# Reordering the Pool engine's work in the attention phase: result sums, residual add, payload copy and row scatter

A Trainium2 kernel in raw Bass, reviewed for correctness before it was run.

## The reference

~~~python
import numpy as np
import jax
import jax.numpy as jnp
def _softmax(x, axis=-1):
    return jax.nn.softmax(x, axis=axis)
def _gelu(x):
    return jax.nn.gelu(x, approximate=True)
def _silu(x):
    return jax.nn.silu(x)
def _sigmoid(x):
    return jax.nn.sigmoid(x)
def _layernorm(x, axis=-1, eps=1e-05):
    m = jnp.mean(x, axis=axis, keepdims=True)
    v = jnp.var(x, axis=axis, keepdims=True)
    return (x - m) / jnp.sqrt(v + eps)
def _scatter_add(tgt, idx, src, axis=0):
    return tgt.at[idx].add(src)
def _segment_sum(src, seg, n):
    return jax.ops.segment_sum(src, seg, n)
kernel_name = 'mk_macaron_d1_jaxref_r8_d97eaf'
def setup_inputs(seed: int=0):
    np.random.seed(seed)
    _w = jnp.asarray
    def _L0_attn_setup():
        import jax, jax.numpy as jnp
        import numpy as np
        HIDDEN = 128
        TILE = 128
        key = jax.random.key(seed)
        ks = jax.random.split(key, 9)
        B, S, D = (2, 512, HIDDEN)
        s = 1.0 / np.sqrt(D)
        return {'batch': jax.random.normal(ks[0], (B, S, D), jnp.float32), 'Wq': jax.random.normal(ks[1], (D, D), jnp.float32) * s, 'bq': jax.random.normal(ks[2], (D,), jnp.float32) * 0.01, 'Wk': jax.random.normal(ks[3], (D, D), jnp.float32) * s, 'bk': jax.random.normal(ks[4], (D,), jnp.float32) * 0.01, 'Wv': jax.random.normal(ks[5], (D, D), jnp.float32) * s, 'bv': jax.random.normal(ks[6], (D,), jnp.float32) * 0.01, 'Wo': jax.random.normal(ks[7], (D, D), jnp.float32) * s, 'bo': jax.random.normal(ks[8], (D,), jnp.float32) * 0.01}
    _L0_attn_in = _L0_attn_setup()
    def _L0_ffn_setup():
        import jax, jax.numpy as jnp
        import numpy as np
        TOP_K = 2
        E = 8
        D = 128
        F = 256
        B, S = (2, 128)
        key = jax.random.key(seed)
        ks = jax.random.split(key, 8)
        sc = 0.02
        return {'x_bsD': jax.random.normal(ks[0], (B, S, D), dtype=jnp.float32), 'router_DE': jax.random.normal(ks[1], (D, E), dtype=jnp.float32) * sc, 'w_in_shared_FD': jax.random.normal(ks[2], (F, D), dtype=jnp.float32) * sc, 'w_out_shared_DF': jax.random.normal(ks[3], (D, F), dtype=jnp.float32) * sc, 'w_swiglu_FD': jax.random.normal(ks[4], (F, D), dtype=jnp.float32) * sc, 'w_in_eDF': jax.random.normal(ks[5], (E, D, F), dtype=jnp.float32) * sc, 'w_swiglu_eDF': jax.random.normal(ks[6], (E, D, F), dtype=jnp.float32) * sc, 'w_out_eFD': jax.random.normal(ks[7], (E, F, D), dtype=jnp.float32) * sc}
    _L0_ffn_in = _L0_ffn_setup()
    _d = {'L0_attn_batch': _L0_attn_in['batch'], 'L0_attn_Wq': _L0_attn_in['Wq'], 'L0_attn_bq': _L0_attn_in['bq'], 'L0_attn_Wk': _L0_attn_in['Wk'], 'L0_attn_bk': _L0_attn_in['bk'], 'L0_attn_Wv': _L0_attn_in['Wv'], 'L0_attn_bv': _L0_attn_in['bv'], 'L0_attn_Wo': _L0_attn_in['Wo'], 'L0_attn_bo': _L0_attn_in['bo'], 'L0_ffn_router_DE': _L0_ffn_in['router_DE'], 'L0_ffn_w_in_shared_FD': _L0_ffn_in['w_in_shared_FD'], 'L0_ffn_w_out_shared_DF': _L0_ffn_in['w_out_shared_DF'], 'L0_ffn_w_swiglu_FD': _L0_ffn_in['w_swiglu_FD'], 'L0_ffn_w_in_eDF': _L0_ffn_in['w_in_eDF'], 'L0_ffn_w_swiglu_eDF': _L0_ffn_in['w_swiglu_eDF'], 'L0_ffn_w_out_eFD': _L0_ffn_in['w_out_eFD']}
    _x0 = _d['L0_attn_batch']
    _d['L0_attn_batch'] = jax.random.normal(jax.random.fold_in(jax.random.key(seed), 1), (16, 512, 128), dtype=_x0.dtype)
    del _x0
    return _d
def reference(L0_attn_batch, L0_attn_Wq, L0_attn_bq, L0_attn_Wk, L0_attn_bk, L0_attn_Wv, L0_attn_bv, L0_attn_Wo, L0_attn_bo, L0_ffn_router_DE, L0_ffn_w_in_shared_FD, L0_ffn_w_out_shared_DF, L0_ffn_w_swiglu_FD, L0_ffn_w_in_eDF, L0_ffn_w_swiglu_eDF, L0_ffn_w_out_eFD):
    def _L0_attn_ref(batch, Wq, bq, Wk, bk, Wv, bv, Wo, bo):
        import jax, jax.numpy as jnp
        import numpy as np
        HIDDEN = 128
        TILE = 128
        B, S, D = batch.shape
        scale = 1.0 / np.sqrt(D)
        T = S // TILE
        q = batch @ Wq.T + bq
        k = batch @ Wk.T + bk
        v = batch @ Wv.T + bv
        k_t = k.reshape(B, T, TILE, D)
        v_t = v.reshape(B, T, TILE, D)
        scores = jnp.einsum('bqd,btkd->btqk', q, k_t) * scale
        w = jax.nn.softmax(scores, axis=-1)
        out = jnp.einsum('btqk,btkd->bqd', w, v_t)
        norm = w.sum(axis=-1).sum(axis=1)[..., None]
        out = out / (norm + 1e-06)
        return out @ Wo.T + bo
    def _L0_ffn_ref(x_bsD, router_DE, w_in_shared_FD, w_out_shared_DF, w_swiglu_FD, w_in_eDF, w_swiglu_eDF, w_out_eFD):
        import jax, jax.numpy as jnp
        import numpy as np
        TOP_K = 2
        E = 8
        D = 128
        F = 256
        B, S = (2, 128)
        b, s, d = x_bsD.shape
        x_aD = x_bsD.reshape(-1, d)
        a = x_aD.shape[0]
        scores_aE = x_aD @ router_DE
        topv_aK, topi_aK = jax.lax.top_k(scores_aE, TOP_K)
        masked_aE = jnp.full_like(scores_aE, -jnp.inf)
        masked_aE = masked_aE.at[jnp.arange(a)[:, None], topi_aK].set(topv_aK)
        gates_Ea = jax.nn.sigmoid(masked_aE.astype(jnp.float32)).astype(x_aD.dtype).T
        routed_in_EaD = x_aD[None, :, :] * gates_Ea[:, :, None]
        routed_in_EaD = jax.lax.stop_gradient(routed_in_EaD)
        mid_EaF = jnp.einsum('ead,edf->eaf', routed_in_EaD, w_in_eDF)
        sw_EaF = jnp.einsum('ead,edf->eaf', routed_in_EaD, w_swiglu_eDF)
        h_EaF = jax.nn.silu(mid_EaF) * sw_EaF
        out_EaD = jnp.einsum('eaf,efd->ead', h_EaF, w_out_eFD)
        shared_aF = jax.nn.silu(x_aD @ w_in_shared_FD.T) * (x_aD @ w_swiglu_FD.T)
        shared_out_aD = jax.lax.stop_gradient(shared_aF @ w_out_shared_DF.T)
        out_aD = shared_out_aD + jnp.sum(out_EaD, axis=0)
        return out_aD.reshape(b, s, d)
    x = L0_attn_batch
    x = x + 0.5 * _L0_ffn_ref(_layernorm(x, axis=-1), L0_ffn_router_DE, L0_ffn_w_in_shared_FD, L0_ffn_w_out_shared_DF, L0_ffn_w_swiglu_FD, L0_ffn_w_in_eDF, L0_ffn_w_swiglu_eDF, L0_ffn_w_out_eFD)
    x = x + _L0_attn_ref(_layernorm(x, axis=-1), L0_attn_Wq, L0_attn_bq, L0_attn_Wk, L0_attn_bk, L0_attn_Wv, L0_attn_bv, L0_attn_Wo, L0_attn_bo)
    x = x + 0.5 * _L0_ffn_ref(_layernorm(x, axis=-1), L0_ffn_router_DE, L0_ffn_w_in_shared_FD, L0_ffn_w_out_shared_DF, L0_ffn_w_swiglu_FD, L0_ffn_w_in_eDF, L0_ffn_w_swiglu_eDF, L0_ffn_w_out_eFD)
    return x
_drawn_inputs = setup_inputs
def setup_inputs(seed=0):
    import zlib
    import numpy as np
    out = dict(_drawn_inputs(seed))
    spreads = {}
    factors = {'L0_attn_bq': 8.0,
     'L0_attn_bk': 8.0,
     'L0_attn_bv': 5.242,
     'L0_attn_bo': 5.433,
     'L0_ffn_router_DE': 8.0,
     'L0_ffn_w_in_shared_FD': 6.836,
     'L0_ffn_w_out_shared_DF': 6.76,
     'L0_ffn_w_swiglu_FD': 6.826,
     'L0_ffn_w_in_eDF': 8.0,
     'L0_ffn_w_swiglu_eDF': 8.0,
     'L0_ffn_w_out_eFD': 8.0}
    for name, (base, spread) in spreads.items():
        noise = np.random.default_rng([zlib.crc32(name.encode()), seed]).standard_normal(out[name].shape)
        drawn = base * np.exp(spread * noise) if base else spread * noise
        out[name] = jnp.asarray(drawn.astype(out[name].dtype))
    for name, factor in factors.items():
        out[name] = (out[name] * factor).astype(out[name].dtype)
    return out
~~~

## The kernel before

This version passed the check below.

Parts that the change does not touch are left out, as marked.

~~~python
from contextlib import ExitStack
import concourse.bass as bass
from concourse import mybir
F32 = mybir.dt.float32
F32R = mybir.dt.float32r
BF16 = mybir.dt.bfloat16
I32 = mybir.dt.int32
U32 = mybir.dt.uint32
ACT = mybir.ActivationFunctionType
ALU = mybir.AluOpType
AXX = mybir.AxisListType.X
P = 128
BT = 4
TOPK = 2
EPS = 1e-5
ds = bass.ds
class Steps:
    def __init__(self, eng, sem, n=0):
        self.eng, self.sem, self.n = eng, sem, n
    def did(self, ins):
        ins.then_inc(self.sem, 1)
        self.n += 1
# ... lines 23 to 27 left out
def macaron(nc, batch, wq, bq, wk, bk, wv, bv, wo, bo, router, w_in_sh, w_out_sh, w_sw_sh,
            w_in_e, w_sw_e, w_out_e, out):
    B, S, D = batch.shape
    E, _, F = w_in_e.shape
    N = B * S
    T = N // P
    NB = T // BT
    W = BT * P
    G = S // P
    FC = F // P
    assert D == P and S == W and FC == 2 and E == 8
    CAP = N + P
    SLOTS = 8
    NT = -(-(TOPK * T + E - 1) // SLOTS) * SLOTS
    NW = NT // SLOTS
    DUMMY = 8
    assert NT - TOPK * T <= DUMMY
    AT_DEST, AT_GATE = D, D + 1
    ROW = D + 2
    PADS = TOPK * N
    SCALE = float(D) ** -0.5
    SENT = BT * TOPK * 16
    RB = 4
    AB = 3
    YBUFS = 4
    EARLY = 0
    GROUPS = [(0, 1), (1, 4), (4, 8), (8, 12), (12, 16)]
    LAST_OF = {hi - 1: g for g, (lo, hi) in enumerate(GROUPS)}
    FIRST_OF = {lo: g for g, (lo, hi) in enumerate(GROUPS)}
    x_t = batch.rearrange("b (j p) d -> p (b j) d", p=P)
    out_t = out.rearrange("b (j p) d -> p (b j) d", p=P)
    pairs = nc.dram_tensor("pairs", [E * CAP + DUMMY * P, ROW], F32).ap()
    results = nc.dram_tensor("results", [PADS + (E + DUMMY) * P, D], F32).ap()
    results_t = results[0:PADS, :].rearrange("(k t p) d -> p k t d", k=TOPK, p=P)
    with ExitStack() as ctx:
        def sb(name, shape, dt=F32, mem=ctx):
            return mem.enter_context(nc.sbuf_tensor(name, shape, dt))
        def sem(name):
            return ctx.enter_context(nc.semaphore(name))
        def sems(name, n):
            return [sem(f"{name}{i}") for i in range(n)]
        bank = [ctx.enter_context(nc.psum_tensor(f"bank{i}", [P, 512], F32)) for i in range(8)]
        X = sb("X", [P, T, D])
        XTR = sb("XTR", [P, N])
        WEH = sb("WEH", [P, E * 2 * F], F32R)
        WEL = sb("WEL", [P, E * 2 * F], F32R)
        WOE = sb("WOE", [P, E * FC * D])
        SHH = sb("SHH", [P, 2 * F], F32R)
        SHL = sb("SHL", [P, 2 * F], F32R)
        WOS = sb("WOS", [P, FC, D])
        WT = sb("WT", [P, 3, D])
        RT = sb("RT", [P, E])
# ... lines 80 to 88 left out
        next_row = sb("next_row", [P, E])
        dest = sb("dest", [P, TOPK, T], I32)
        pad_rows = sb("pad_rows", [P, E, ROW])
        pad_at = sb("pad_at", [1, E], I32)
# ... lines 93 to 107 left out
        SC = sb("SC", [P, BT, E])
        TOP = sb("TOP", [P, 2, BT, 8])
        TOPI = sb("TOPI", [P, BT, 8], U32)
        TNH = sb("TNH", [P, 2, BT, TOPK])
        HOT = sb("HOT", [P, BT, TOPK, E])
        HOTB = sb("HOTB", [P, BT, E], BF16)
        RANK = sb("RANK", [P, BT, E])
        PICK = sb("PICK", [P, BT, TOPK, E])
        POS = sb("POS", [P, RB, BT, TOPK], U32)
# ... lines 117 to 119 left out
        k = dict((n, sem(n)) for n in (
            "router_loaded weights_loaded small_loaded bias_loaded prep_turned prep_split prep_folded prep_done consts "
            "table_done pads_written padded "
            "std1 stats1 normed xt_turned xt_copied xt_split scored topped gate_raw gated picked ranked "
            "rank_taken pay1 placed up0 up1 silu0 silu1 hid0 hid1 down shared_added xt_high weights_high "
            "xs_turned xs_high xs_low e_up e_silu e_hid e_turned e_copied e_down e_out "
            "summed a_added a_stats a_log a_rstd a_shift a_normed a_turned a_copied q_made k_made v_made "
# ... lines 127 to 130 left out
        scattered1 = sems("scattered1_", RB)
        scattered2 = sems("scattered2_", AB)
        xs_loaded = sems("xs_loaded", SLOTS)
        y_sent = sems("y_sent", SLOTS)
# ... lines 135 to 144 left out
        def x_tile(b, j):
            return X[:, BT * b + j:BT * b + j + 1, :]
        def chunk(ap, j):
            return ap[:, j * P:(j + 1) * P]
        vec_at = [0]
        def pe_rank(pe, n, to):
# ... lines 151 to 181 left out
        def dve_pick(dve, st, n):
# ... lines 183 to 187 left out
            st.did(dve.tensor_tensor(HOT[:, :, :, :],
                                     TOPI[:, :, 0:TOPK].unsqueeze(3).to_broadcast([P, BT, TOPK, E]),
                                     expert_no[:, :].unsqueeze(1).unsqueeze(1).to_broadcast([P, BT, TOPK, E]),
                                     ALU.is_equal))
            st.settle()
            dve.tensor_tensor(HOTB[:, :, :], HOT[:, :, 0, :], HOT[:, :, 1, :], ALU.add).then_inc(k["picked"], 1)
        def dve_place(dve, st, n, buf, ranks):
# ... lines 195 to 200 left out
            st.did(dve.tensor_tensor(PICK[:, :, :, :], HOT[:, :, :, :],
                                     RANK[:, :, :].unsqueeze(2).to_broadcast([P, BT, TOPK, E]), ALU.mult))
            st.settle()
            with nc.allow_low_precision(reason="row numbers: whole, below 2^24"):
                dve.tensor_reduce(POS[:, buf, :, :], PICK[:, :, :, :], AXX, ALU.add).then_inc(k["placed"], 1)
        def pool_scatter(pool, n, buf, pay, sent):
            pool.wait_ge(k["pay1"], n + 1)
            pool.wait_ge(k["gated"], n + 1)
            pool.wait_ge(k["placed"], n + 1)
            for j in range(BT):
                for c in range(TOPK):
                    pool.indirect_dma_start(pairs, bass.IndirectOffsetOnAxis(ap=POS[:, buf, j, c:c + 1], axis=0),
                                            pay[:, c, j, :], None).then_inc(sent, 16)
        def dve_table(dve, st, ffn):
            dve.wait_ge(k["rank_taken"], NB * (ffn + 1))
# ... lines 216 to 218 left out
            st.settle()
            st.did(dve.tensor_scalar(tcnt_i[:, 0, :], cnt, float(P - 1), None, ALU.add))
            st.settle()
            st.did(dve.tensor_scalar(tcnt_i[:, 1, :], tcnt_i[:, 0, :], 7, None, ALU.arith_shift_right))
            st.settle()
            st.did(dve.tensor_copy(tiles, tcnt_i[:, 1, :]))
# ... lines 225 to 236 left out
            st.did(dve.tensor_tensor(tbl, tbl, tiles.unsqueeze(1).to_broadcast([1, NT, E]), ALU.mult))
            st.did(dve.tensor_scalar(expert_of[:, :], ex, float(E - 1), None, ALU.min))
            st.settle()
            st.did(dve.tensor_reduce(gone, tbl, AXX, ALU.add))
# ... lines 241 to 244 left out
            st.did(dve.tensor_tensor(row, tile_no[:, :], gone, ALU.subtract))
            st.did(dve.tensor_scalar(ex, ex, float(CAP), None, ALU.mult))
            st.did(dve.tensor_reduce(words_f[:, :], expert_of[:, :].rearrange("a (r u) -> a r u", u=SLOTS), AXX, ALU.add))
            st.settle()
# ... lines 249 to 253 left out
        def sp_pad(sp, ffn):
# ... lines 255 to 258 left out
            for e in range(E):
                row = sp.snap(pads[e], min_val=e * CAP, max_val=e * CAP + N)
                sp.dma_start(pairs[ds(row, P), :], pad_rows[:, e, :]).then_inc(k["padded"], 16)
            sp.wait_ge(k["padded"], 16 * E * (ffn + 1))
        with ExitStack() as mem, nc.Block() as block:
            PAY = sb("PAY1", [P, RB, TOPK, BT, ROW], mem=mem)
            XT1 = XTR[:, 0:RB * W].rearrange("p (r w) -> p r w", r=RB)
            XTH = sb("XTH1", [P, RB, W], F32R, mem=mem)
            XTL = sb("XTL1", [P, RB, W], F32R, mem=mem)
            SSG = sb("SSG1", [P, FC, W], mem=mem)
            HID = sb("HID1", [P, 3, FC * W], mem=mem)
# ... lines 270 to 272 left out
            SHT = sb("SHT", [P, 2 * F], mem=mem)
# ... lines 274 to 278 left out
            ST = sb("ST1", [P, T, 6], mem=mem)
            MV = sb("MV1", [P, T, 2], mem=mem)
            SD = sb("SD1", [P, T], mem=mem)
            RST = sb("RST1", [P, T], mem=mem)
            @block.sync
            def _(sp):
# ... lines 285 to 296 left out
                sp.wait_ge(k["consts"], 1)
                sp.dma_start(pairs[E * CAP:E * CAP + DUMMY * P, :].rearrange("(e p) r -> p e r", p=P),
                             pad_rows[:, :, :]).then_inc(k["pads_written"], 16)
                st3 = stage[:, :].rearrange("p (e g f) -> p e g f", e=E, g=2)
# ... lines 301 to 307 left out
            def _(pool):
                st = Steps(pool, pool_s)
                for m, v in ((ident, 0.0), (before, 1.0), (ones, 1.0), (eps_c, EPS)):
                    ins = pool.memset(m[tuple(slice(None) for _ in m.shape)], v)
                    if m is not eps_c:
                        st.did(ins)
# ... lines 314 to 320 left out
                st.did(pool.iota(ints[:, 0:E], pattern=[[CAP, E]], base=0, channel_multiplier=0))
                st.did(pool.iota(dest[:, :, :], pattern=[[N, TOPK], [P, T]], base=0, channel_multiplier=1))
                st.settle()
                st.did(pool.tensor_copy(expert_no[:, :], ints[:, E:2 * E]))
# ... lines 325 to 340 left out
                for b in range(NB):
                    pool_scatter(pool, b, b % RB, PAY[:, b % RB, :, :, :], scattered1[b % RB])
                    if b == 1:
                        pool.wait_ge(k["pads_written"], 16)
# ... lines 345 to 351 left out
            def _(act):
# ... lines 353 to 372 left out
                def second(b):
                    act.wait_ge(k["normed"], b + 1)
                    act.activation(PAY[:, b % RB, 1, :, 0:D], PAY[:, b % RB, 0, :, 0:D], ACT.Copy).then_inc(k["pay1"], 1)
                def gate(b):
                    act.wait_ge(k["topped"], b + 1)
                    act.activation(TNH[:, b % 2, :, :], TOP[:, b % 2, :, 0:TOPK], ACT.Tanh, scale=0.5)\
                       .then_inc(k["gate_raw"], 1)
                def silu(b, c):
# ... lines 381 to 406 left out
            def _(dve):
# ... lines 408 to 423 left out
                def norm(b):
# ... lines 425 to 428 left out
                    for j in range(BT):
                        t = BT * b + j
                        ins = dve.tensor_scalar(PAY[:, b % RB, 0, j:j + 1, 0:D], x_tile(b, j), MV[:, t, 0:1],
                                                RST[:, t:t + 1], ALU.subtract, ALU.mult)
                    ins.then_inc(k["normed"], 1)
                def gate(b):
                    dve.wait_ge(k["gate_raw"], b + 1)
                    dve.tensor_copy(PAY[:, b % RB, :, :, AT_DEST:AT_DEST + 1].bitcast(I32),
                                    dest[:, :, BT * b:BT * b + BT].unsqueeze(3))
                    dve.tensor_scalar(PAY[:, b % RB, :, :, AT_GATE:AT_GATE + 1],
                                      TNH[:, b % 2, :, :].rearrange("p j c -> p c j").unsqueeze(3),
                                      0.5, 0.5, ALU.mult, ALU.add).then_inc(k["gated"], 1)
                def low(b):
                    dve.wait_ge(k["xt_high"], b + 1)
# ... lines 443 to 471 left out
                def bias_weights():
# ... lines 473 to 479 left out
                    st.settle()
                    st.did(dve.tensor_scalar(bias_lo[:, :, :], bias_lo[:, :, :], ident[0:2, 1:2], None, ALU.mult))
                    st.settle()
                    st.did(dve.scalar_tensor_tensor(out=bias2[:, :, :], in0=bias_hi[:, :, :].bitcast(F32),
# ... lines 484 to 527 left out
            def _(pe):
# ... lines 529 to 554 left out
                def turn(b):
                    if b:
                        pe.wait_ge(k["xt_high"], b)
                    pe_turn(pe, b, PAY[:, b % RB, :, :, :], bank[0])
                def turn_weights():
                    pe.wait_ge(k["small_loaded"], 7 * 16)
# ... lines 561 to 647 left out
        def experts(ffn):
            done = NT * ffn
            with ExitStack() as mem, nc.Block() as block:
                XS = sb(f"XS{ffn}", [P, SLOTS, ROW], mem=mem)
                YO = sb(f"YO{ffn}", [P, SLOTS, D], mem=mem)
                XSH = sb(f"XSH{ffn}", [P, 2, P], F32R, mem=mem)
                XSL = sb(f"XSL{ffn}", [P, 2, P], F32R, mem=mem)
                SG = sb(f"SG{ffn}", [P, 2, F], mem=mem)
                H = sb(f"H{ffn}", [P, 2, F], mem=mem)
                HT = sb(f"HT{ffn}", [P, 2, F], mem=mem)
# ... lines 658 to 660 left out
                def _(dve):
                    for i in range(-2, NT + 2):
# ... lines 663 to 667 left out
                        if 0 <= i - 2 < NT:
                            u = (i - 2) % SLOTS
                            dve.wait_ge(k["e_down"], done + i - 1)
                            if done + i - 2 >= SLOTS:
                                dve.wait_ge(y_sent[u], 16 * ((done + i - 2) // SLOTS))
                            dve.tensor_scalar(YO[:, u, :], bank[6 + i % 2][:, 0:D], 0.5, None, ALU.mult)\
                               .then_inc(k["e_out"], 1)
                        if 0 <= i + 2 < NT:
                            dve.wait_ge(k["xs_high"], done + i + 3)
                            dve.tensor_tensor(XSL[:, i % 2, :], bank[i % 2][:, 0:P], XSH[:, i % 2, :].bitcast(F32),
                                              ALU.subtract).then_inc(k["xs_low"], 1)
                @block.gpsimd
                def _(pool):
                    for i in range(NT):
                        u = i % SLOTS
                        pool.wait_ge(k["e_out"], done + i + 1)
                        pool.indirect_dma_start(
                            results, bass.IndirectOffsetOnAxis(ap=XS[:, u, AT_DEST:AT_DEST + 1].bitcast(U32), axis=0),
                            YO[:, u, :], None).then_inc(y_sent[u], 16)
                    for s in y_sent:
                        pool.wait_ge(s, 16 * (done + NT) // SLOTS)
                @block.sync
                def _(sp):
                    rows = [sp.alloc_register(f"row{ffn}_{i}") for i in range(SLOTS)]
                    for r in range(NW):
                        sp.reg_load(rows, row_of[0:1, r * SLOTS:(r + 1) * SLOTS])
                        for u in range(SLOTS):
                            row = sp.snap(rows[u], min_val=0, max_val=E * CAP + (DUMMY - 1) * P)
                            if r + done // SLOTS:
                                sp.wait_ge(y_sent[u], (r + done // SLOTS) * 16)
                            sp.dma_start(XS[:, u, :], pairs[ds(row, P), :]).then_inc(xs_loaded[u], 16)
                @block.scalar
                def _(act):
                    for i in range(-2, NT + 1):
                        if 0 <= i < NT:
                            act.wait_ge(k["e_up"], done + i + 1)
                            act.activation(SG[:, i % 2, :], bank[2 + i % 2][:, 0:F], ACT.Silu, scale=gate(i))\
                               .then_inc(k["e_silu"], 1)
                        if 0 <= i - 1 < NT:
                            act.wait_ge(k["e_turned"], done + i)
                            act.activation(HT[:, (i - 1) % 2, :], bank[4 + (i - 1) % 2][:, 0:F], ACT.Copy)\
                               .then_inc(k["e_copied"], 1)
                        if 0 <= i + 2 < NT:
                            act.wait_ge(k["xs_turned"], done + i + 3)
                            act.activation(XSH[:, i % 2, :], bank[i % 2][:, 0:P], ACT.Copy).then_inc(k["xs_high"], 1)
                @block.tensor
                def _(pe):
                    pe.wait_ge(k["table_done"], ffn + 1)
                    words = [pe.alloc_register(f"word{ffn}_{i}") for i in range(2)]
                    numbers = [pe.alloc_register(f"expert{ffn}_{i}") for i in range(4)]
                    def load_word(r):
                        pe.reg_load(words[r % 2], words_of[0:1, r:r + 1])
                    def unpack(i):
                        pe.reg_alu(numbers[i % 4], words[i // SLOTS % 2], 3 * (i % SLOTS), ALU.logical_shift_right)
                        pe.reg_alu(numbers[i % 4], numbers[i % 4], E - 1, ALU.bitwise_and)
                    def expert(i):
                        return pe.snap(numbers[i % 4], min_val=0, max_val=E - 1)
                    load_word(0)
                    for i in range(-2, NT + 2):
                        if 0 <= i < NT:
                            unpack(i)
                            e = expert(i)
                            ps = bank[2 + i % 2][:, :]
                            hi, lo = XSH[:, i % 2, :], XSL[:, i % 2, :]
                            pe.wait_ge(k["xs_low"], done + i + 1)
                            pe.matmul(ps, lo, WEH[:, ds(e * 2 * F, 2 * F)], start=True, stop=False)
                            pe.matmul(ps, hi, WEL[:, ds(e * 2 * F, 2 * F)], start=False, stop=False)
                            pe.matmul(ps, hi, WEH[:, ds(e * 2 * F, 2 * F)], start=False, stop=True)\
                              .then_inc(k["e_up"], 1)
                            if i % SLOTS == 2 and i // SLOTS + 1 < NW:
                                load_word(i // SLOTS + 1)
                        if 0 <= i - 2 < NT:
                            e = expert(i - 2)
                            pe.wait_ge(k["e_copied"], done + i - 1)
                            if i >= NT:
                                pe.wait_ge(k["e_out"], done + i - 3)
                            for c in range(FC):
                                mm = pe.matmul(bank[6 + i % 2][:, 0:D], HT[:, i % 2, c * P:(c + 1) * P],
                                               WOE[:, ds(e * FC * D + c * D, D)], start=(c == 0), stop=(c == FC - 1))
                            mm.then_inc(k["e_down"], 1)
                        if 0 <= i - 1 < NT:
                            pe.wait_ge(k["e_hid"], done + i)
                            for c in range(FC):
                                mm = pe.transpose(chunk(bank[4 + (i - 1) % 2], c), H[:, (i - 1) % 2, c * P:(c + 1) * P],
                                                  ident[:, :])
                            mm.then_inc(k["e_turned"], 1)
                        if 0 <= i + 2 < NT:
                            u = (i + 2) % SLOTS
                            pe.wait_ge(xs_loaded[u], 16 * ((done + i + 2) // SLOTS + 1))
                            pe.transpose(bank[i % 2][:, 0:P], XS[:, u, 0:D], ident[:, :]).then_inc(k["xs_turned"], 1)
        experts(0)
        with ExitStack() as mem, nc.Block() as block:
            PAY = sb("PAY2", [P, AB, TOPK, BT, ROW], mem=mem)
            Y2 = sb("Y2", [P, 2, TOPK, BT, D], mem=mem)
            AN = sb("AN", [P, 2, BT, D], mem=mem)
            AXT = sb("AXT", [P, 2, W], mem=mem)
            QT = sb("QT", [P, 2, W], mem=mem)
            KT = sb("KT", [P, 2, W], mem=mem)
            V = sb("V", [P, 2, G, D], mem=mem)
            PR = sb("PR", [P, 2, BT, W], mem=mem)
            PT = sb("PT", [P, 2, W], mem=mem)
            NM = sb("NM", [P, 2, BT, G], mem=mem)
            SUM = sb("SUM", [P, 2, BT, G], mem=mem)
            WR = sb("WR", [P, BT, G], mem=mem)
            WS = sb("WS", [P, BT, G], mem=mem)
            WN = sb("WN", [P, BT, 1], mem=mem)
            WG = sb("WG", [P, BT, G], mem=mem)
            SA = sb("SA", [P, BT, 6], mem=mem)
            MA = sb("MA", [P, 4, BT, 2], mem=mem)
            LA = sb("LA", [P, BT], mem=mem)
            RA = sb("RA", [P, 4, BT], mem=mem)
            NA = sb("NA", [P, 4, BT], mem=mem)
            SR = sb("SR", [P, BT, 6], mem=mem)
            MR = sb("MR", [P, 4, BT, 2], mem=mem)
            LR = sb("LR", [P, BT], mem=mem)
            RR = sb("RR", [P, 4, BT], mem=mem)
            GE = sb("GE", [P, 2, BT, TOPK], mem=mem)
            KH = sb("KHa", [P, 2, W], F32R, mem=mem)
            KL = sb("KLa", [P, 2, W], F32R, mem=mem)
            SSG = sb("SSGa", [P, FC, W], mem=mem)
            HID = Y2[:, :, :, :, :].rearrange("p b c j d -> p b (c j d)")
            @block.sync
            def _(sp):
                for b in range(NB):
                    if b >= 2:
                        sp.wait_ge(k["a_added"], b - 1)
                    for c in range(TOPK):
                        sp.dma_start(Y2[:, b % 2, c, :, :], results_t[:, c, BT * b:BT * b + BT, :])\
                            .then_inc(y_loaded[b % 2], 16)
                sp_pad(sp, 1)
            @block.gpsimd
            def _(pool):
                def total(b):
                    pool.wait_ge(y_loaded[b % 2], 32 * (b // 2 + 1))
                    pool.tensor_tensor(Y2[:, b % 2, 0, :, :], Y2[:, b % 2, 0, :, :], Y2[:, b % 2, 1, :, :], ALU.add)\
                        .then_inc(k["summed"], 1)
                def added(b):
                    pool.wait_ge(k["summed"], b + 1)
                    pool.tensor_tensor(x_block(b), x_block(b), Y2[:, b % 2, 0, :, :], ALU.add)\
                        .then_inc(k["a_added"], 1)
                def second(b):
                    pool.wait_ge(k["normed"], NB + b + 1)
                    pool.tensor_copy(PAY[:, b % AB, :, :, AT_DEST:AT_DEST + 1].bitcast(I32),
                                     dest[:, :, BT * b:BT * b + BT].unsqueeze(3))
                    pool.tensor_copy(PAY[:, b % AB, 1, :, 0:D], PAY[:, b % AB, 0, :, 0:D]).then_inc(k["pay1"], 1)
                def scatter(b):
                    pool_scatter(pool, NB + b, b % AB, PAY[:, b % AB, :, :, :], scattered2[b % AB])
                for i in range(-13, NB):
                    if 0 <= i + 12 < NB:
                        added(i + 12)
                    if 0 <= i < NB:
                        second(i)
                    if 0 <= i + 13 < NB:
                        total(i + 13)
                    if 0 <= i < NB:
                        scatter(i)
                for n in range(AB):
                    pool.wait_ge(scattered2[n], SENT * len(range(n, NB, AB)))
            @block.vector
            def _(dve):
                st = Steps(dve, vec, vec_at[0])
                dve.wait_ge(k["table_done"], 1)
                def moments_a(b):
                    dve.wait_ge(k["a_added"], b + 1)
                    for j in range(BT):
                        ins = dve.bn_stats(SA[:, j, :], x_tile(b, j).rearrange("p a d -> p (a d)"))
                    st.did(ins)
                    st.settle()
                    for j in range(BT):
                        ins = dve.bn_aggr(MA[:, b % 4, j, :], SA[:, j, :])
                    ins.then_inc(k["a_stats"], 1)
                def shift(b):
                    dve.wait_ge(k["a_rstd"], b + 1)
                    dve.scalar_tensor_tensor(out=NA[:, b % 4, :], in0=MA[:, b % 4, :, 0], scalar=-1.0, in1=RA[:, b % 4, :],
                                             op0=ALU.mult, op1=ALU.mult).then_inc(k["a_shift"], 1)
                def maximum(b, a):
                    dve.wait_ge(s_made[a], b + 1)
                    dve.tensor_reduce(NM[:, b % 2, a, :], bank[4 + a % 2][:, :].rearrange("p (g c) -> p g c", c=P),
                                      AXX, ALU.max, negate=True).then_inc(m_ready[a], 1)
                def weigh(b):
                    for a in range(BT):
                        dve.wait_ge(probs_ready[a], b + 1)
                    sm = SUM[:, b % 2, :, :]
                    st.did(dve.reciprocal(WR[:, :, :], sm))
                    st.settle()
                    st.did(dve.tensor_tensor(WS[:, :, :], WR[:, :, :], sm, ALU.mult))
                    st.settle()
                    st.did(dve.tensor_reduce(WN[:, :, :], WS[:, :, :].unsqueeze(2), AXX, ALU.add))
                    st.settle()
                    st.did(dve.scalar_tensor_tensor(out=WS[:, :, :], in0=WN[:, :, :].to_broadcast([P, BT, G]), scalar=1e-6,
                                                    in1=sm, op0=ALU.add, op1=ALU.mult))
                    st.settle()
                    dve.reciprocal(WG[:, :, :], WS[:, :, :]).then_inc(k["weighed"], 1)
                def scale(b, h):
                    dve.wait_ge(k["weighed"], b + 1)
                    e4 = PR[:, b % 2, 2 * h:2 * h + 2, :].rearrange("p a (g c) -> p (a g) c", c=P)
                    w4 = WG[:, 2 * h:2 * h + 2, :].rearrange("p a g -> p (a g)")
                    dve.tensor_tensor(e4, e4, w4.unsqueeze(2).to_broadcast([P, 2 * G, P]), ALU.mult)\
                       .then_inc(scaled[h], 1)
                def update(b):
                    for a in range(BT):
                        dve.wait_ge(av_made[a], b + 1)
                    dve.tensor_tensor(x_block(b), bank[2][:, :].rearrange("p (j d) -> p j d", d=D), x_block(b), ALU.add)\
                       .then_inc(k["updated"], 1)
                def moments_r(b):
                    dve.wait_ge(k["updated"], b + 1)
                    for j in range(BT):
                        ins = dve.bn_stats(SR[:, j, :], x_tile(b, j).rearrange("p a d -> p (a d)"))
                    st.did(ins)
                    st.settle()
                    for j in range(BT):
                        ins = dve.bn_aggr(MR[:, b % 4, j, :], SR[:, j, :])
                    ins.then_inc(k["r_stats"], 1)
                def norm(b):
                    dve.wait_ge(k["r_rstd"], b + 1)
                    if b >= AB:
                        dve.wait_ge(scattered2[b % AB], SENT * (b // AB))
                    for j in range(BT):
                        ins = dve.tensor_scalar(PAY[:, b % AB, 0, j:j + 1, 0:D], x_tile(b, j), MR[:, b % 4, j, 0:1],
                                                RR[:, b % 4, j:j + 1], ALU.subtract, ALU.mult)
                    ins.then_inc(k["normed"], 1)
                def top(b):
                    dve_top(dve, st, NB + b)
                def pick(b):
                    dve_pick(dve, st, NB + b)
                def gate(b):
                    dve.wait_ge(k["gate_raw"], NB + b + 1)
                    st.did(dve.tensor_scalar(GE[:, b % 2, :, :], GE[:, b % 2, :, :], 1.0, None, ALU.add))
                    st.settle()
                    dve.reciprocal(PAY[:, b % AB, :, :, AT_GATE:AT_GATE + 1],
                                   GE[:, b % 2, :, :].rearrange("p j c -> p c j").unsqueeze(3)).then_inc(k["gated"], 1)
                def place(b):
                    dve_place(dve, st, NB + b, b % AB, bank[1])
                for i in range(-3, NB + 3):
                    if 0 <= i + 3 < NB:
                        moments_a(i + 3)
                    if 0 <= i - 1 < NB:
                        weigh(i - 1)
                        scale(i - 1, 0)
                    if 0 <= i < NB:
                        maximum(i, 1)
                    if 0 <= i - 3 < NB:
                        top(i - 3)
                        pick(i - 3)
                        gate(i - 3)
                    if 0 <= i < NB:
                        maximum(i, 2)
                    if 0 <= i - 3 < NB:
                        place(i - 3)
                    if 0 <= i - 1 < NB:
                        scale(i - 1, 1)
                    if 0 <= i - 2 < NB:
                        update(i - 2)
                        moments_r(i - 2)
                    if 0 <= i < NB:
                        maximum(i, 3)
                    if 0 <= i - 2 < NB:
                        norm(i - 2)
                    if 0 <= i + 3 < NB:
                        shift(i + 3)
                    if 0 <= i + 1 < NB:
                        maximum(i + 1, 0)
                dve_table(dve, st, 1)
                for i in range(-2, EARLY):
                    dve_shared_step(dve, i, 0, EARLY, KH, KL, SSG, HID)
                vec_at[0] = st.n
            @block.scalar
            def _(act):
                act.preload_act_table_set("natural_log_exp_and_others")
                def deviation_a(b):
                    act.wait_ge(k["a_stats"], b + 1)
                    act.activation(LA[:, :], MA[:, b % 4, :, 1], ACT.Ln, bias=eps_c[:, :]).then_inc(k["a_log"], 1)
                    if b >= 4:
                        act.wait_ge(k["a_normed"], b - 3)
                    act.wait_ge(k["a_log"], b + 1)
                    act.activation(RA[:, b % 4, :], LA[:, :], ACT.Exp, scale=-0.5).then_inc(k["a_rstd"], 1)
                def normalise(b):
                    act.wait_ge(k["a_shift"], b + 1)
                    if b >= 2:
                        act.wait_ge(k["a_turned"], b - 1)
                    for j in range(BT):
                        ins = act.activation(AN[:, b % 2, j, :], X[:, BT * b + j, :], ACT.Identity,
                                             bias=NA[:, b % 4, j:j + 1], scale=RA[:, b % 4, j:j + 1])
                    ins.then_inc(k["a_normed"], 1)
                def copy_turned(b):
                    act.wait_ge(k["a_turned"], b + 1)
                    if b >= 2:
                        act.wait_ge(k["v_made"], b - 1)
                    act.activation(AXT[:, b % 2, :], bank[0][:, :], ACT.Copy).then_inc(k["a_copied"], 1)
                def query(b):
                    act.wait_ge(k["q_made"], b + 1)
                    if b >= 2:
                        act.wait_ge(s_made[BT - 1], b - 1)
                    act.activation(QT[:, b % 2, :], bank[0][:, :], ACT.Identity, bias=bq_s[:, :], scale=SCALE)\
                       .then_inc(k["q_ready"], 1)
                def key(b):
                    act.wait_ge(k["k_made"], b + 1)
                    if b >= 2:
                        act.wait_ge(s_made[BT - 1], b - 1)
                    act.activation(KT[:, b % 2, :], bank[3][:, :], ACT.Identity, bias=bk_s[:, :])\
                       .then_inc(k["k_ready"], 1)
# ... lines 969 to 1001 left out
                def gate(b):
                    act.wait_ge(k["topped"], NB + b + 1)
                    if b >= 2:
                        act.wait_ge(k["gated"], NB + b - 1)
                    act.activation(GE[:, b % 2, :, :], TOP[:, b % 2, :, 0:TOPK], ACT.Exp, scale=-1.0)\
                       .then_inc(k["gate_raw"], 1)
                for i in range(-3, NB + 2):
# ... lines 1009 to 1043 left out
            def _(pe):
# ... lines 1045 to 1107 left out
                def turn_kept(b):
                    if b + 2 < NB:
                        pe.wait_ge(k["v_ready"], b + 3)
                    else:
                        pe.wait_ge(k["xt_copied"], NB + b)
                    pe_turn(pe, NB + b, PAY[:, b % AB, :, :, :], bank[3])
                def route(b):
                    pe_score(pe, NB + b, XTR[:, W * b:W * (b + 1)])
# ... lines 1116 to 1155 left out
        with ExitStack() as mem, nc.Block() as block:
            YF = sb("YF", [P, YBUFS, TOPK, BT, D], mem=mem)
            KH = sb("KHf", [P, 2, W], F32R, mem=mem)
            KL = sb("KLf", [P, 2, W], F32R, mem=mem)
            SSG = sb("SSGf", [P, FC, W], mem=mem)
            HID = sb("HIDf", [P, 2, FC * W], mem=mem)
            @block.sync
            def _(sp):
                for b in range(NB + 3):
                    if b < NB:
                        if b >= YBUFS:
                            sp.wait_ge(k["combined"], b - YBUFS + 1)
                        for c in range(TOPK):
                            sp.dma_start(YF[:, b % YBUFS, c, :, :], results_t[:, c, BT * b:BT * b + BT, :])\
                                .then_inc(yf_loaded[b % YBUFS], 16)
# ... lines 1171 to 1201 left out
_INS = ["L0_attn_batch", "L0_attn_Wq", "L0_attn_bq", "L0_attn_Wk", "L0_attn_bk", "L0_attn_Wv", "L0_attn_bv",
        "L0_attn_Wo", "L0_attn_bo", "L0_ffn_router_DE", "L0_ffn_w_in_shared_FD", "L0_ffn_w_out_shared_DF",
        "L0_ffn_w_swiglu_FD", "L0_ffn_w_in_eDF", "L0_ffn_w_swiglu_eDF", "L0_ffn_w_out_eFD"]
def kernel(**inputs):
# ... lines 1206 to 1210 left out
    for name in _INS:
        a = np.ascontiguousarray(inputs[name])
        arrays[name] = a
        args.append(nc.dram_tensor(name, a.shape, mybir.dt.from_np(a.dtype), kind="ExternalInput").ap())
    shape = arrays["L0_attn_batch"].shape
    args.append(nc.dram_tensor("out", shape, F32, kind="ExternalOutput").ap())
# ... lines 1217 to 1220 left out
~~~

## The change

The Pool stream of the attention phase is rescheduled so that the first FFN's residual add runs five blocks ahead of the second router's payload work instead of thirteen. The eight indirect DMAs of a block are issued in three groups, with `total` and `added` of a later block placed between them, so that descriptor generation and elementwise work interleave. The waits on `pay1`, `gated` and `placed` are taken once, before a block's first row group.

~~~diff
--- before.py
+++ after.py
@@ -809,19 +809,29 @@
                     pool.wait_ge(k["normed"], NB + b + 1)
                     pool.tensor_copy(PAY[:, b % AB, :, :, AT_DEST:AT_DEST + 1].bitcast(I32),
                                      dest[:, :, BT * b:BT * b + BT].unsqueeze(3))
                     pool.tensor_copy(PAY[:, b % AB, 1, :, 0:D], PAY[:, b % AB, 0, :, 0:D]).then_inc(k["pay1"], 1)
-                def scatter(b):
-                    pool_scatter(pool, NB + b, b % AB, PAY[:, b % AB, :, :, :], scattered2[b % AB])
-                for i in range(-13, NB):
-                    if 0 <= i + 12 < NB:
-                        added(i + 12)
+                def scatter(b, j):
+                    if j == 0:
+                        pool.wait_ge(k["pay1"], NB + b + 1)
+                        pool.wait_ge(k["gated"], NB + b + 1)
+                        pool.wait_ge(k["placed"], NB + b + 1)
+                    for c in range(TOPK):
+                        pool.indirect_dma_start(pairs, bass.IndirectOffsetOnAxis(ap=POS[:, b % AB, j, c:c + 1], axis=0),
+                                                PAY[:, b % AB, c, j, :], None).then_inc(scattered2[b % AB], 16)
+                for i in range(-5, NB):
                     if 0 <= i < NB:
                         second(i)
-                    if 0 <= i + 13 < NB:
-                        total(i + 13)
-                    if 0 <= i < NB:
-                        scatter(i)
+                        scatter(i, 0)
+                    if 0 <= i + 5 < NB:
+                        total(i + 5)
+                    if 0 <= i < NB:
+                        scatter(i, 1)
+                        scatter(i, 2)
+                    if 0 <= i + 5 < NB:
+                        added(i + 5)
+                    if 0 <= i < NB:
+                        scatter(i, 3)
                 for n in range(AB):
                     pool.wait_ge(scattered2[n], SENT * len(range(n, NB, AB)))
             @block.vector
             def _(dve):
~~~

## The check

The check is the build for the chip, then a run in the instruction-level simulator with its race detector on. The run must end, and the outputs must be finite and agree with the reference within bounds. The ways it can end:

A. it passes
B. a data race: two accesses to the same memory (SBUF, PSUM or DRAM) that nothing orders, a PSUM bank conflict among them
C. a semaphore race: a wait that different increments can meet, or an increment or clear that is not ordered with a wait and can change what the wait sees
D. deadlock or hang: instructions wait on each other for ever, whether the build finds the cycle, the simulator stops, or the run times out
E. NaN or inf turns up in an output or on the way
F. wrong values: finite, but they differ from the reference by more than the check allows
G. a read of memory that was never written or still holds another tile's data, or an access out of bounds
H. the build refuses the kernel: no space, an operand or instruction that the hardware rules do not allow, or a check of the builder such as low-precision accumulation
I. the chip stops the program with an error

## The review, before the run

Sizes: N = 8192, T = 64, NB = 16, AB = 3, SENT = 128.

**Order of Pool against Vector (most risk).** The new Pool loop starts at `range(-5, NB)`. Trips -5 to -1 run only `total(i + 5)` and `added(i + 5)`, so blocks 0 to 4 are added and `a_added` reaches 5.

Trip 0 begins with `second(0)`, whose first instruction is `pool.wait_ge(k["normed"], NB + b + 1)`, that is 17. The first phase leaves `normed` at 16, one increment per block. The 17th must come from the Vector stream's `norm(0)`. `added(5)` stands after this wait in trip 0.

The Vector loop is unchanged: `for i in range(-3, NB + 3)`. Its first item is `moments_a(i + 3)`, which waits `dve.wait_ge(k["a_added"], b + 1)`. `norm(i - 2)` comes late in the same trip.
- Trip 1: `moments_a(4)` needs `a_added` >= 5, which is met.
- Trip 2: `moments_a(5)` needs `a_added` >= 6. `norm(0)` stands behind it in this trip.

The cycle is therefore: Pool `second(0)` waits for `norm(0)`; `norm(0)` is behind `moments_a(5)` on Vector; `moments_a(5)` waits for `added(5)`; `added(5)` is behind `second(0)` on Pool. Each engine takes its own stream in order, and no other code shown increments `a_added` or gives Pool another way past `normed`.

The next wait would also fail. `scatter(0, 0)` waits `placed` >= 17, and `place(i - 3)` puts `place(0)` in Vector trip 3, behind `moments_a(6)`, which needs `a_added` >= 7. With this Vector order, the adds must be at least seven blocks ahead when a scatter is reached. The old loop ran `added(i + 12)` before `second(i)`, so 13 adds were done by trip 0 and both waits could be met.

SP does not break the cycle. It loads through b = 6 (`a_added` >= 5) and stops at b = 7, which needs 6. Loaded data does not move Pool past `second(0)`.

**Y2.** `total(b)` waits `y_loaded[b % 2]` >= 32·(b//2+1), two loads of 16 per use. SP reloads a half only after `a_added` >= b - 1, so block b - 2 has been consumed. `added(b)` waits `summed` >= b + 1, which orders the two Pool instructions. Safe.

**X.** `added(b)` writes `x_block(b)`, and `moments_a(b)` reads it after `a_added`. Safe.

**PAY and POS.** `scatter(b, 0)` waits `pay1`, `gated` and `placed` for the block, and j = 1 to 3 follow in program order, so one wait covers all. `norm(b)` waits `scattered2[b % AB]` >= 128·(b//3) before reusing a buffer, and `place(b)` comes later on Vector. Safe.

**scattered2 counts.** Four j times two c times 16 is 128 per block, equal to SENT. The final waits use 6, 5 and 5 blocks for n = 0, 1, 2. They match.

**Indices and dtypes.** The scatter keeps the old operands: `POS[:, b % AB, j, c:c + 1]` and `PAY[:, b % AB, c, j, :]`. The view passed before was `PAY[:, b % AB, :, :, :]` indexed `[:, c, j, :]`, which is the same element range. The build has nothing new to refuse.

**Numerics.** The arithmetic is the same; only its order in the stream changes.

**Earlier failure.** Before the stall only totals and adds 0 to 4 run in the changed code, and each is semaphore-ordered. No race or bad read comes first.

The least trust goes to the lead of five in `range(-5, NB)` against `moments_a(i + 3)` and `norm(i - 2)`, which are five blocks apart on Vector with the former first.

A 1%, B 1%, C 1%, D 95%, E 0.5%, F 0.5%, G 0.5%, H 0.3%, I 0.2%.
Forecast: D

## The result

The version deadlocked.

~~~text
DeadlockException: Deadlock detected!
simulate(): machine quiescent with 15 timeline(s) still parked — deadlock:
  core 0 I-11705: parked on SemWait { wait: SyncWait { sync_type: semaphore, id: 151, ant_name: Some("a_added"), wait_mode: sem_ge_imm, wait_value: Some(6), wait_reg: None }, receive_overhead_ns: 0 }
  core 0 I-11814: parked on SemWait { wait: SyncWait { sync_type: semaphore, id: 117, ant_name: Some("normed"), wait_mode: sem_ge_imm, wait_value: Some(17), wait_reg: None }, receive_overhead_ns: 35 }
  core 0 I-11815: parked on DeviceAcquire { device: Engine { engine: Pool, component: WAIT_STAGE }, role: OTHER, parts: DeviceParts { mask: 65535, mode: 0 } }
  core 0 I-11818: parked on DeviceAcquire { device: Engine { engine: Pool, component: WAIT_STAGE }, role: OTHER, parts: DeviceParts { mask: 65535, mode: 0 } }
  core 0 I-12439: parked on SemWait { wait: SyncWait { sync_type: semaphore, id: 151, ant_name: Some("a_added"), wait_mode: sem_ge_imm, wait_value: Some(6), wait_reg: None }, receive_overhead_ns: 7 }
  core 0 I-12440: parked on DeviceAcquire { device: Engine { engine: DVE, component: WAIT_STAGE }, role: OTHER, parts: DeviceParts { mask: 65535, mode: 0 } }
  core 0 I-12441: parked on DeviceAcquire { device: Engine { engine: DVE, component: WAIT_STAGE }, role: OTHER, parts: DeviceParts { mask: 65535, mode: 0 } }
  core 0 I-12442: parked on DeviceAcquire { device: Engine { engine: DVE, component: WAIT_STAGE }, role: OTHER, parts: DeviceParts { mask: 65535, mode: 0 } }
  core 0 I-12444: parked on DeviceAcquire { device: Engine { engine: DVE, component: WAIT_STAGE }, role: OTHER, parts: DeviceParts { mask: 65535, mode: 0 } }
  core 0 I-12445: parked on DeviceAcquire { device: Engine { engine: DVE, component: WAIT_STAGE }, role: OTHER, parts: DeviceParts { mask: 65535, mode: 0 } }
  core 0 I-12446: parked on DeviceAcquire { device: Engine { engine: DVE, component: WAIT_STAGE }, role: OTHER, parts: DeviceParts { mask: 65535, mode: 0 } }
  core 0 I-12447: parked on DeviceAcquire { device: Engine { engine: DVE, component: WAIT_STAGE }, role: OTHER, parts: DeviceParts { mask: 65535, mode: 0 } }
  core 0 I-12450: parked on DeviceAcquire { device: Engine { engine: DVE, component: WAIT_STAGE }, role: OTHER, parts: DeviceParts { mask: 65535, mode: 0 } }
  core 0 I-13875: parked on SemWait { wait: SyncWait { sync_type: semaphore, id: 213, ant_name: Some("m_ready1"), wait_mode: sem_ge_imm, wait_value: Some(3), wait_reg: None }, receive_overhead_ns: 4 }
[cut]
~~~

## The repair

A later version passed the same check. Against the failing version:

~~~diff
--- before.py
+++ after.py
@@ -812,29 +812,29 @@
                     pool.tensor_copy(PAY[:, b % AB, 1, :, 0:D], PAY[:, b % AB, 0, :, 0:D]).then_inc(k["pay1"], 1)
                 def scatter(b, j):
                     if j == 0:
                         pool.wait_ge(k["pay1"], NB + b + 1)
                         pool.wait_ge(k["gated"], NB + b + 1)
                         pool.wait_ge(k["placed"], NB + b + 1)
                     for c in range(TOPK):
                         pool.indirect_dma_start(pairs, bass.IndirectOffsetOnAxis(ap=POS[:, b % AB, j, c:c + 1], axis=0),
                                                 PAY[:, b % AB, c, j, :], None).then_inc(scattered2[b % AB], 16)
-                for i in range(-5, NB):
+                for i in range(-8, NB):
                     if 0 <= i < NB:
                         second(i)
                         scatter(i, 0)
-                    if 0 <= i + 5 < NB:
-                        total(i + 5)
+                    if 0 <= i + 8 < NB:
+                        total(i + 8)
                     if 0 <= i < NB:
                         scatter(i, 1)
                         scatter(i, 2)
-                    if 0 <= i + 5 < NB:
-                        added(i + 5)
+                    if 0 <= i + 8 < NB:
+                        added(i + 8)
                     if 0 <= i < NB:
                         scatter(i, 3)
                 for n in range(AB):
                     pool.wait_ge(scattered2[n], SENT * len(range(n, NB, AB)))
             @block.vector
             def _(dve):
                 st = Steps(dve, vec, vec_at[0])
                 dve.wait_ge(k["table_done"], 1)
                 def moments_a(b):
~~~

## Which parts matter

Each of these was run through the same check:

- only the part of the repair at lines 821 to 821 (from `for i in range(-5, NB):`) of the failing version: deadlocked, as before
- only the part of the repair at lines 825 to 826 (from `if 0 <= i + 5 < NB:`) of the failing version: deadlocked, as before
- only the part of the repair at lines 830 to 831 (from `if 0 <= i + 5 < NB:`) of the failing version: deadlocked, as before
- the repair without its part at lines 821 to 821 (from `for i in range(-5, NB):`) of the failing version: deadlocked, as before
- the repair without its part at lines 825 to 826 (from `if 0 <= i + 5 < NB:`) of the failing version: deadlocked, as before
- the repair without its part at lines 830 to 831 (from `if 0 <= i + 5 < NB:`) of the failing version: deadlocked, as before

## Why

Two streams wait on each other, because the Pool engine now runs the residual adds too few blocks ahead of the second router's payload work.

**Pool, in code order.** The loop is `for i in range(-5, NB):`. Trips -5 to -1 run `total(i + 5)` and `added(i + 5)`, so blocks 0 to 4 are added and `a_added` stands at 5. Trip 0 begins with `second(i)`, whose first instruction is `pool.wait_ge(k["normed"], NB + b + 1)`, which is 17. `added(5)` comes later in that trip.

**Vector, in code order.** A trip begins with `moments_a(i + 3)` and reaches `norm(i - 2)` near its end. Trip 2 therefore begins with `moments_a(5)`, whose `dve.wait_ge(k["a_added"], b + 1)` needs 6. `norm(0)`, which would raise `normed` to 17, stands behind it.

So Pool's `second(0)` waits for Vector's `norm(0)`. That stands behind `moments_a(5)`, which waits for Pool's `added(5)`, and that stands behind `second(0)`.

The message agrees. I-11814 is parked on `normed` at 17, with instructions behind it on Pool's wait stage. I-12439 is parked on `a_added` at 6, followed by entries on the DVE wait stage. I-11705 also waits for `a_added` at 6. This fits the SP load of block 7, which needs b - 1 = 6, though the tool names no engine there. `m_ready1` at 3 is what `maximum(2, 1)` would give, also behind `moments_a(5)` in Vector trip 2. The waiter's code is left out.

**The lead that is needed.** Let L be the lead; Pool has done L + i adds on reaching `second(i)`, until all NB are done.
- `second(i)` needs `norm(i)`, in Vector trip i + 2, behind `moments_a(i + 5)`. That needs i + 6 adds, so L >= 6.
- `scatter(i, 0)` needs `place(i)`, in Vector trip i + 3, behind `moments_a(i + 6)`. That needs i + 7 adds, so L >= 7.

The old loop had L = 13. The failing one has 5, and the repair has 8, so both waits can be met. The repair cures the fault: the waits and counts are untouched, and the missing adds now come before the wait that depends on them.

All three parts of the repair are needed together, as the runs of parts show. The messages of those runs are not printed; by reading, each stops as follows.
- Range alone: trips -8 to -6 do nothing, and the schedule is the failing one.
- `total` alone, or everything but the range: the first `total` is block 3. It needs `y_loaded[1]` at 64, but SP's load of block 3 waits for `a_added` at 2.
- `added` alone: `added(3)` needs `summed` at 4 after only `total(0)`.
- Everything but `total`: `added(0)` comes in trip -8, while `total(0)`, which it needs, comes in trip -5.
- Everything but `added`: `total(2)` in trip -6 needs a load that waits for `added(0)`, which comes in trip -5.

Splitting the scatter by row group does not by itself cause the deadlock; the passing version keeps it.

The evidence does not settle whether a lead of 7 would pass. The lines shown ask for no more, but much of the Scalar and Tensor streams is left out, and 6 and 7 were not run.

## On a chip

The fault should hang a chip too, since the cycle lies in the program's own semaphore waits and in-order streams, not in a rule of the checker. The Trainium skill, on the page "Debugging Trainium Hangs", lists an unsatisfiable set of semaphore waits as a cause of kernel hangs; a run on a chip was not run.

## The review in hindsight

The review was right in letter and in cause. The deciding step was to count adds per trip on Pool ("`a_added` reaches 5") and set that number against the Vector loop, which the change leaves alone: "Trip 2: `moments_a(5)` needs `a_added` >= 6. `norm(0)` stands behind it in this trip." Two of the tool's parked waits, `normed` at 17 and `a_added` at 6, are the two it named.

It also predicted that SP "stops at b = 7, which needs 6", which fits the other parked wait on `a_added`. It looked past the first stall to the `placed` wait as well, and so gave a bound of seven blocks. The repair's lead of eight lies above that bound, though seven itself was not run. No step of the review is contradicted by the result.

## What to carry to other kernels

When a software-pipelined loop on one engine has its lead shortened, compute a lower bound for the lead from the other engines' loops. For each wait, find the trip in which its increment is issued, then find every wait that stands before that increment in the same stream.
Do this for all waits of a trip: here the payload wait asks for a lead of six, and the scatter's wait asks for seven.
When a lead is changed, move the loop's start and every stage that shares the lead together; each partial change run here deadlocked as well.
